# A change to a kernel

A Trainium2 kernel in raw Bass. Each change is traced through the code before it is run; then its result is given, and at the end why.

## The inputs

From the reference program:

~~~python
kernel_name = 'mk_vit_tower_d1_tok_img256_r4_ecae91'
~~~

The reference program's inputs, by name, type and shape:

~~~text
x: float32 [32, 64, 64, 1]
L0_tok_p_w: float32 [3, 32]
L0_tok_p_b: float32 [32]
L0_tok_fw1: float32 [4, 32, 32, 12, 12, 2]
L0_tok_fw2: float32 [4, 32, 32, 12, 12, 2]
L0_tok_w_w: float32 [4, 32, 32]
L0_tok_w_b: float32 [4, 32]
L0_tok_bn_g: float32 [4, 32]
L0_tok_bn_b: float32 [4, 32]
L0_tok_q_w: float32 [32, 1]
L0_tok_q_b: float32 [1]
L0_attn_W_qkv: float32 [192, 64]
L0_attn_b_qkv: float32 [192]
L0_attn_kln_w: float32 [16, 1, 4]
L0_attn_kln_b: float32 [16, 1, 4]
L0_attn_vln_w: float32 [16, 1, 4]
L0_attn_vln_b: float32 [16, 1, 4]
L0_attn_W_proj: float32 [64, 64]
L0_attn_b_proj: float32 [64]
L0_ffn_Wr: float32 [64, 64]
L0_ffn_br: float32 [64]
L0_ffn_W1: float32 [64, 64, 128]
L0_ffn_b1: float32 [64, 128]
L0_ffn_W2: float32 [64, 128, 64]
L0_ffn_b2: float32 [64, 64]
~~~

## The kernel

This version passes the check below. Parts that the changes do not touch are left out, as marked.

~~~python
import concourse.bass as bass
from concourse import mybir
from contextlib import ExitStack
import numpy as np
B, S, CH, LAYERS = 32, 64, 32, 4
QG, JN = 4, 8
KX, KY = 24, 12
KG = KX // QG
GM = KG * KY * 2
NPIX = S * S
CW = 512
NC = NPIX // CW
YF = KY * 2
XB = 4
MK = 6
MSTEPS = KG * KY // MK
EPS = 1e-5
EXPERTS, TOKENS = 64, B * S
SLOT_TILES = 2 * TOKENS // 128 + EXPERTS
PCOLS = 128 + 3
def constants():
    f = np.float64
# ... lines 23 to 53 left out
    grid = np.stack([np.repeat(lin, S), np.tile(lin, S), np.ones(NPIX, np.float32)])
    mask = np.kron(np.eye(16), np.ones((4, 4))) / S
    iota = np.tile(np.arange(64), (128, 1))
# ... lines 57 to 62 left out
def vit_tower(nc, x, lift_w, fw1, fw2, w_w, scales, q_w, q_b, W_qkv, b_qkv, kln_w, kln_b, vln_w, vln_b,
              W_proj, b_proj, Wr, br, wexp, b2, c_tri, c_pid, c_fy, c_fx, c_tx, c_ty, c_ident, c_avg, c_grid, c_mask, c_iota,
              c_f1, c_f2, c_gs,
              slots_x, slots_y, pixels_out, spectra_x, spectra_y, out):
    fp32 = mybir.dt.float32
    ALU = mybir.AluOpType
    ACT = mybir.ActivationFunctionType
    ctx = ExitStack()
    with ctx:
        def sb(name, shape, dt=fp32):
            return ctx.enter_context(nc.sbuf_tensor(name, shape, dt))
        def sem(name):
            return ctx.enter_context(nc.semaphore(name))
        big = sb("big", [128, JN, NPIX])
        modes = sb("modes", [128, B * GM])
        wmode = sb("wmode", [128, CH, GM])
        work = sb("work", [128, 8896])
        xmode = modes[:, :].rearrange("p (b f) -> p b f", b=B)
        z1t = modes[0:96, 0:2048].rearrange("p (s n) -> p s n", s=4)
        vch = work[:, 0:2048].rearrange("p (s n) -> p s n", s=4)
        vt = work[:, 2048:4096].rearrange("p (s n) -> p s n", s=4)
        cy_ = work[:, 4096:5632]
        dx_ = work[:, 5632:7168]
        xj = work[:, 8320:8896]
        xrow = work[0:4, 0:4608]
        xin = work[:, 4608:5632].rearrange("p (n y) -> p n y", n=B // 2)
        xk = work[0:64, 5632:7168]
        xs_ = work[0:96, 7168:7360].rearrange("p (m f) -> p m f", m=8)
        gsum = work[:, 7360:7504]
        f1, f2 = work[:, 7504:7600], work[0:64, 7600:7648].rearrange("p (a f) -> p a f", a=2)
        gspec = work[0:12, 7648:7792]
        typix = modes[0:103, 2048:4096].rearrange("p (s n) -> p s n", s=2)
        z1mix = modes[0:103, 0:2048].rearrange("p (s n) -> p s n", s=4)
        ymode = work[:, 0:4608].rearrange("p (b f) -> p b f", b=B)
        wring = work[:, 4608:7680].rearrange("p (s m c) -> p s m c", s=2, c=128)
        xslot = work[:, 7680:8896].rearrange("p (s n) -> p s n", s=2)
        xring = xslot[:, :, 32:].rearrange("p s (m t b) -> p s m t b", m=MK, t=3)
        z1 = work[:, 4608:6144]
        yq = work[:, 6144:6720]
        stats = work[:, 8064:8448].rearrange("p (n s) -> p n s", s=6)
        yp = work[:, 7488:8064]
        yt = work[0:96, 6720:7488]
        wflat = wmode[:, :, :].rearrange("p o f -> p (o f)")
        flat = big[:, :, :].rearrange("p j n -> p (j n)")
        pos = [0]
        def tail(n, rows=128):
            pos[0] += n
            return flat[0:rows, pos[0] - n:pos[0]]
        TT = 16
        res = tail(1024)
        xn, xc, sq = tail(1024), tail(2048), tail(2048)
        red, red2, red3 = tail(512), tail(512), tail(512)
        kv = tail(2048)
        xt, rt = tail(2048, 65), tail(2048, 65)
        qt, kvm, ct = tail(2048, 64), tail(2048, 64), tail(2048, 64)
        gl, lg, comb = tail(1024), tail(1024), tail(1024)
        mx, ixf, gate = tail(128), tail(128), tail(64)
        acc = tail(1024)
        first, second, chosen = tail(1024), tail(1024), tail(1024)
        before = tail(17 * 64)
        pos_ = xc[:, 0:1024]
        ntile, base = tail(64), tail(64)
        run = [tail(128), tail(128)]
        slotf, texf = tail(32), tail(1)
        ones_m = tail(128)
        xg = wflat[:, 3072:4096].rearrange("p (s n) -> p s n", s=4)
        xgt = tail(1024).rearrange("p (s n) -> p s n", s=2)
        hid = tail(1024).rearrange("p (s n) -> p s n", s=2)
        yg = tail(512).rearrange("p (s n) -> p s n", s=2)
        ysel = [gl, lg]
        assert pos[0] <= JN * NPIX
        wpos = [0]
        def tailw(n, rows):
            wpos[0] += n
            return modes[0:rows, wpos[0] - n:wpos[0]]
        wqkv, wproj, wroute = tailw(192, 65), tailw(64, 65), tailw(64, 65)
        b2all, mask, iota, lnwb = tailw(64, 64), tailw(64, 64), tailw(64, 128), tailw(256, 128)
        tri, pid = tailw(128, 128), tailw(1, 128)
        wt = wflat[:, 0:3072].rearrange("p (s k n) -> p s k n", s=4, k=4)
        qscaled = sb("qscaled", [128, 32])
        shift = work[:, 8192:8320]
        proj = work[:, 0:8192].rearrange("p (j h n) -> p j h n", j=JN, h=2)
        ixs = sb("ixs", [128, 128], mybir.dt.uint32)
        slot = sb("slot", [128, 32], mybir.dt.uint32)
        texp = sb("texp", [1, 128], mybir.dt.int32)
        fy, fx = sb("fy", [128, 48]), sb("fx", [128, 48])
        tx, ty = sb("tx", [96, 256]), sb("ty", [96, 256])
        ident, avg = sb("ident", [128, 128]), sb("avg", [128, 128])
        liftx = work[0:4, 7792:7920]
        liftg = work[0:12, 7920:8048]
        liftt = sb("liftt", [128, 7])
        lmix = sb("lmix", [7, 128])
        params = sb("params", [128, LAYERS, PCOLS])
        cur = sb("cur", [128, PCOLS])
        bn = sb("bn", [128, 16])
        qcol = sb("qcol", [128, 32])
        qb = sb("qb", [128, 1])
        qbias = sb("qbias", [128, 1])
        banks = [ctx.enter_context(nc.psum_tensor(f"bank{i}", [128, 512], fp32)) for i in range(8)]
        PA, PB, PC, PD = banks[0:2], banks[2:4], banks[4:6], banks[6:8]
        consts_in = sem("consts_in")
        zeroed = sem("zeroed")
        a_full, b_full, c_full, d_full = sem("a_full"), sem("b_full"), sem("c_full"), sem("d_full")
        a_free, b_free, c_free, d_free = sem("a_free"), sem("b_free"), sem("c_free"), sem("d_free")
        first_in, rows_in, pix_in = sem("first_in"), sem("rows_in"), [sem("pix_in0"), sem("pix_in1")]
        xs_ready, lmix_ready = sem("xs_ready"), sem("lmix_ready")
        v_ready, v_copied = sem("v_ready"), sem("v_copied")
        v_free = sem("v_free")
        x_sent, x_in = sem("x_sent"), sem("x_in")
        y_sent = sem("y_sent")
        pads_clear = sem("pads_clear")
        w_in, w_used = sem("w_in"), sem("w_used")
        cur_ready = sem("cur_ready")
        ring_clear = sem("ring_clear")
        exp_dve, exp_act = sem("exp_dve"), sem("exp_act")
        y_done = sem("y_done")
        yq_in, yp_ready = sem("yq_in"), sem("yp_ready")
        stat_done = sem("stat_done")
        bn_chain, bn_mm, bn_sq, bn_done = sem("bn_chain"), sem("bn_mm"), sem("bn_sq"), sem("bn_done")
        pool_past, dve_past, pe_past = sem("pool_past"), sem("dve_past"), sem("pe_past")
        out_sent, q_prep = sem("out_sent"), sem("q_prep")
        tail_in, ones_set, tail_chain = sem("tail_in"), sem("ones_set"), sem("tail_chain")
        pixels_sent, res_in, xn_ready, xt_full, xt_ready = sem("pixels_sent"), sem("res_in"), sem("xn_ready"), sem("xt_full"), sem("xt_ready")
        var_ready, std_ready = sem("var_ready"), sem("std_ready")
        kv_full, q_full, qt_ready, kv_taken, kv_ready = (sem("kv_full"), sem("q_full"), sem("qt_ready"),
                                                         sem("kv_taken"), sem("kv_ready"))
        kvm_full, kvm_ready, att_full, rt_ready = sem("kvm_full"), sem("kvm_ready"), sem("att_full"), sem("rt_ready")
        proj_full, gelu_ready, lg_full, lg_taken = sem("proj_full"), sem("gelu_ready"), sem("lg_full"), sem("lg_taken")
        dif_ready, exp_ready, comb_ready = sem("dif_ready"), sem("exp_ready"), sem("comb_ready")
        ct_full, ct_ready, bias_full, acc_ready = sem("ct_full"), sem("ct_ready"), sem("bias_full"), sem("acc_ready")
        slots_zeroed, chosen_ready, tot_full = sem("slots_zeroed"), sem("chosen_ready"), sem("tot_full")
        texf_ready, texr_full, texp_ready, slot_ready = (sem("texf_ready"), sem("texr_full"), sem("texp_ready"),
                                                         sem("slot_ready"))
        scattered = sem("scattered")
        wt_in, xg_in = [sem(f"wt_in{s}") for s in range(4)], [sem(f"xg_in{s}") for s in range(4)]
        yg_out = [sem("yg_out0"), sem("yg_out1")]
        xg_turned, xgt_ready, hid_full, hid_ready = sem("xg_turned"), sem("xgt_ready"), sem("hid_full"), sem("hid_ready")
        yg_full, yg_ready = sem("yg_full"), sem("yg_ready")
        gathered, sum_ready = [sem("gathered0"), sem("gathered1")], sem("sum_ready")
        A0, B0, C0, D0 = 2, 2, 2, 14
        AM, AI, AF = MSTEPS, 32, 64
        BI, BF = 32, 64
        CI, CF = 48, 32
        DI, DF = 48, 16
        AL, BL, CL, DL = AM + AI + AF, BI + BF, CI + CF, DI + DF
        GROUPS = SLOT_TILES // 4
        NFIRST = 16 * (5 + 2 * QG)
        NCONST = 16 * (5 * QG + 6 + 1)
        XJ = 16 * QG
        block = ctx.enter_context(nc.Block())
        @block.sync
        def _(sp):
            sp.dma_start(f1, c_f1).then_inc(first_in, 16)
            for a in range(2):
                sp.dma_start(xin[a * 64:(a + 1) * 64], x.rearrange("(n a) x y o -> a x n (y o)", a=2)[a]).then_inc(first_in, 16)
            sp.dma_start(f2, c_f2.rearrange("(a y) f -> y a f", a=2)).then_inc(first_in, 16)
            sp.dma_start(gspec, c_gs).then_inc(first_in, 16)
            sp.wait_ge(zeroed, 5)
            for g in range(QG):
                r = slice(g * CH, (g + 1) * CH)
                sp.dma_start(liftx[g:g + 1, r], lift_w[0:1, :]).then_inc(first_in, 16)
                sp.dma_start(liftg[g * 3:g * 3 + 3, r], lift_w[1:4, :]).then_inc(first_in, 16)
            def load_weights(l):
                for g in range(QG):
                    fw = (fw1, fw2)[g // 2]
                    k0 = (g % 2) * GM
                    sp.dma_start(wmode[g * CH:(g + 1) * CH, :, :], fw[l, :, :, k0:k0 + GM]).then_inc(w_in, 16)
            def send_spectra(l):
                def send(j):
                    sp.wait_ge(d_free, D0 + l * DL + DI + j * 2 + 4)
                    sp.dma_start(spectra_x[bass.ds(j, 1)].rearrange("a p f -> (a p) f"), xj[:, :]).then_inc(x_sent, 16)
                def fetch(j):
                    sp.wait_ge(x_sent, (l * JN + j + 2) * 16)
                    src = spectra_x[bass.ds(j, 1)].rearrange("a (q c) f -> c (a q) f", q=QG)
                    for g in range(QG):
                        sp.dma_start(xmode[g * CH:(g + 1) * CH, :, :].rearrange("p (q j) f -> p j q f", q=QG)[:, j],
                                     src[:, :, g * GM:(g + 1) * GM]).then_inc(x_in, 16)
                with sp.Fori(0, JN) as j:
                    send(j)
                    fetch(j)
            def send_mixed(j):
                sp.dma_start(spectra_y[bass.ds(j, 1)].rearrange("a p q f -> (a p) q f"),
                             ymode.rearrange("p (q j) f -> p j q f", q=QG)[:, j]).then_inc(y_sent, 16)
            def fetch_mixed(l, j, sent=JN):
                sp.wait_ge(y_sent, (l * JN + sent) * 16)
                src = spectra_y[bass.ds(j, 1)].rearrange("a (g o) q f -> o (a q) g f", g=QG)
                for q in range(QG):
                    sp.dma_start(yq[q * CH:(q + 1) * CH, :].rearrange("p (g f) -> p g f", g=QG),
                                 src[:, q, :, :]).then_inc(yq_in, 16)
            xv = x.rearrange("(q j) (k r) y o -> j k q (r y o)", q=QG, k=4)
            gv = c_grid.rearrange("p (k n) -> k p n", k=4)
            def pixels(j, k):
                sp.dma_start(typix[96:100, k % 2, :], xv[j, k]).then_inc(pix_in[k % 2], 16)
                sp.dma_start(typix[100:103, k % 2, :], gv[k]).then_inc(pix_in[k % 2], 16)
# ... lines 257 to 265 left out
            for dst, src in ((fy, c_fy), (fx, c_fx), (tx, c_tx), (ty, c_ty), (ident, c_ident), (avg, c_avg)):
                sp.dma_start(dst[:, :], src).then_inc(consts_in, 16)
            sp.dma_start(qb[:, :], q_b.rearrange("(a c) -> a c", a=1).broadcast_to([128, 1])).then_inc(consts_in, 16)
            sp.wait_ge(xs_ready, 1)
# ... lines 270 to 279 left out
            def first_group(j, last):
                if not last:
                    sp.wait_ge(yp_ready, j + 1)
                    fetch_mixed(0, j + 1)
                for k in range(2):
                    sp.wait_ge(b_full, B0 + j * 4 + k + 1)
                    pixels(j, k + 2)
                if not last:
                    for k in range(2):
                        sp.wait_ge(b_full, B0 + j * 4 + k + 3)
                        pixels(j + 1, k)
# ... lines 291 to 293 left out
            def rest_of_layer(l):
                sp.wait_ge(a_free, A0 + l * AL + AM + 2)
                send_mixed(0)
                fetch_mixed(l, 0, 1)
                with sp.Fori(1, JN) as j:
                    send_mixed(j)
                with sp.Fori(0, JN - 1) as j:
                    sp.wait_ge(yp_ready, l * JN + j + 1)
                    fetch_mixed(l, j + 1)
            def next_layer(l):
                sp.wait_ge(w_used, l + 1)
                load_weights(l + 1)
                send_spectra(l)
# ... lines 307 to 312 left out
            for dst, src in ((wqkv[0:64, :], W_qkv), (wqkv[64:65, :], b_qkv.rearrange("(a n) -> a n", a=1)),
                             (wproj[0:64, :], W_proj), (wproj[64:65, :], b_proj.rearrange("(a n) -> a n", a=1)),
                             (wroute[0:64, :], Wr), (wroute[64:65, :], br.rearrange("(a n) -> a n", a=1)),
                             (b2all, b2), (mask, c_mask), (iota, c_iota), (tri, c_tri), (pid, c_pid)):
                sp.dma_start(dst, src).then_inc(tail_in, 16)
            for n, src in enumerate((kln_w, vln_w, kln_b, vln_b)):
                sp.dma_start(lnwb[:, n * 64:(n + 1) * 64],
                             src.rearrange("h (a o) d -> a (h o d)", a=1).broadcast_to([128, 64])).then_inc(tail_in, 16)
            sp.wait_ge(b_free, B0 + LAYERS * BL - BF + JN * 2 + 2)
            pv = pixels_out.rearrange("(q j) (h r n) -> r q j h n", q=QG, h=2, r=4)
# ... lines 323 to 329 left out
            def experts(i, s):
                return nc.values_load_multi_w_load_instructions(texp[0:1, bass.ds(i * 16 + s * 4, 8)],
                                                                engines=(mybir.EngineType.SP,), min_val=0,
                                                                max_val=EXPERTS - 1)[1]
            def weights(s, es):
                for k in range(4):
                    sp.dma_start(wt[:, s, k, :], wexp[bass.ds(es[k], 1), :, :].rearrange("e p n -> (e p) n")).then_inc(wt_in[s], 16)
# ... lines 337 to 352 left out
        def _(pool):
# ... lines 354 to 364 left out
            def clear_ring(l):
                pool.sem_inc(pool_past, 1)
                pool.memset(xslot[:, :, 0:32], 0.0).then_inc(pads_clear, 1)
                pool.wait_ge(pads_clear, l + 1)
                pool.sem_inc(pool_past, 1)
                pool.memset(work[:, 4608:7680], 0.0).then_inc(ring_clear, 1)
            pool.wait_ge(x_in, JN * XJ)
            clear_ring(0)
# ... lines 373 to 378 left out
            for n, (dst, value) in enumerate(fills):
                if n:
                    pool.wait_ge(ones_set, n)
                pool.memset(dst, value).then_inc(ones_set, 1)
            pool.wait_ge(slots_zeroed, 32)
            pool.wait_ge(slot_ready, 1)
            for k in range(2):
                for t in range(TT):
                    pool.indirect_dma_start(slots_x, bass.IndirectOffsetOnAxis(ap=slot[:, k * TT + t:k * TT + t + 1], axis=0),
                                            xn[:, t * 64:(t + 1) * 64], None).then_inc(scattered, 16)
            def send(i, s):
                pool.wait_ge(yg_ready, i * 2 + s + 3)
                pool.dma_start(slots_y[bass.ds((i * 2 + s) * 512, 512), :].rearrange("(k p) n -> p k n", k=4),
                               yg[:, s, :].rearrange("p (k n) -> p k n", k=4)).then_inc(yg_out[s], 16)
# ... lines 393 to 403 left out
        def _(act):
            act.wait_ge(consts_in, NCONST)
            def forward(l):
                def apply(j, c):
                    act.wait_ge(v_free, (l * JN + j) * NC + c + 1)
                    act.wait_ge(v_copied, (l * JN + j) * NC + c + 1)
                    act.activation(vch[:, c % 4, :], big[:, j, c * CW:(c + 1) * CW], ACT.Relu, bias=bn[:, 9:10],
                                   scale=bn[:, 8:9]).then_inc(v_ready, 1)
                def cy_out(j, c):
                    act.wait_ge(b_full, B0 + l * BL + BI + j * NC + c + 1)
                    act.activation(cy_.rearrange("p (f x) -> p f x", f=YF)[:, :, c * 8:(c + 1) * 8],
                                   PB[c % 2][:, 0:192].rearrange("p (x f) -> p f x", x=8), ACT.Copy).then_inc(b_free, 1)
                def x_out(j, h):
                    act.wait_ge(d_full, D0 + l * DL + DI + j * 2 + h + 1)
                    dst = xj.rearrange("p (k y r) -> p y k r", k=KX, y=KY)[:, h * 6:h * 6 + 6]
                    act.activation(dst, PD[h][:, 0:288].rearrange("p (y k r) -> p y k r", y=6, k=KX),
                                   ACT.Copy).then_inc(d_free, 1)
                def group(j, last):
                    for c in range(NC):
                        if c < NC - 3:
                            apply(j, c + 3)
                        elif not last:
                            apply(j + 1, c - (NC - 3))
                        if c == 0:
                            act.wait_ge(c_free, C0 + l * CL + CI + j * 4 + 2)
                        cy_out(j, c)
                    act.wait_ge(x_sent, (l * JN + j + 1) * 16)
                    x_out(j, 0)
                    x_out(j, 1)
# ... lines 433 to 437 left out
            def mixing(l):
                act.wait_ge(x_in, (l + 1) * JN * XJ)
                def xs(k, h):
                    act.wait_ge(a_full, A0 + l * AL + k * 2 + h - 1)
                    src = xmode[:, :, bass.ds(k * YF + h * 12, 12)].rearrange("p b (m r) -> p m r b", r=2)
                    act.activation(xring[:, h, :, 0, :], src[:, :, 1, :], ACT.Copy, scale=-1.0).then_inc(exp_act, 1)
                    act.activation(xring[:, h, :, 1, :], src[:, :, 0, :], ACT.Copy).then_inc(exp_act, 1)
                    act.activation(xring[:, h, :, 2, :], src[:, :, 1, :], ACT.Copy).then_inc(exp_act, 1)
                def y_out(k, h):
                    act.wait_ge(a_full, A0 + l * AL + k * 2 + h + 1)
                    dst = ymode[:, :, bass.ds(k * YF + h * 12, 12)].rearrange("p b m -> p m b")
                    act.activation(dst, PA[h][:, 32:416].rearrange("p (m b) -> p m b", b=B), ACT.Copy).then_inc(a_free, 1)
                xs(0, 0)
                with act.Fori(0, KG - 1) as k:
# ... lines 452 to 458 left out
            def inverse(l):
                def z1_out(j, p):
                    if p == 0:
                        act.wait_ge(d_full, D0 + l * DL + j * 6)
                    act.wait_ge(c_full, C0 + l * CL + j * 6 + p + 1)
                    dst = z1.rearrange("p (x f) -> p x f", f=YF)[:, :, p * 4:p * 4 + 4]
                    act.activation(dst, PC[p % 2][:, 0:256].rearrange("p (x f) -> p x f", f=4),
                                   ACT.Copy).then_inc(c_free, 1)
                def u_out(j, c):
                    full, free, P, base = ((a_full, a_free, PA, A0 + l * AL + AM), (b_full, b_free, PB, B0 + l * BL))[c % 2]
                    act.wait_ge(full, base + j * 4 + c // 2 + 1)
                    act.activation(big[:, j, c * CW:(c + 1) * CW], P[(c // 2) % 2][:, :], ACT.Identity,
                                   bias=cur[:, 128:129]).then_inc(free, 1)
                for p in range(6):
                    z1_out(0, p)
                def group(j, last):
                    for c in range(NC):
                        u_out(j, c)
                        if c >= 4 and c < 7 and not last:
                            z1_out(j + 1, 2 * (c - 4))
                            z1_out(j + 1, 2 * (c - 4) + 1)
                with act.Fori(0, JN - 1) as j:
                    group(j, False)
                group(JN - 1, True)
            def norm(l):
                act.wait_ge(bn_sq, 2 * l + 1)
                act.activation(bn[:, 5:6], bn[:, 4:5], ACT.Sqrt).then_inc(bn_sq, 1)
            with act.Fori(0, LAYERS - 1) as l:
                mixing(l)
                act.wait_ge(cur_ready, l + 1)
                act.wait_ge(slots_zeroed, 32)
                inverse(l)
                norm(l)
                act.wait_ge(bn_done, l + 1)
                forward(l)
            mixing(LAYERS - 1)
            act.wait_ge(cur_ready, LAYERS)
            inverse(LAYERS - 1)
            norm(LAYERS - 1)
            act.wait_ge(ring_clear, LAYERS + 1)
            b0 = B0 + LAYERS * BL - BF
            with act.Fori(0, JN) as j:
                for h in range(2):
                    act.wait_ge(v_free, j * NC + (LAYERS - 1) * JN * NC + h * 4 + 8)
                    act.activation(proj[:, j, h, :], PB[h][:, :], ACT.Identity, bias=qbias[:, 0:1]).then_inc(b_free, 1)
            def deviation(n, scale, bias):
                act.wait_ge(var_ready, n)
                act.activation(red3[:, 0:bias], red2[:, 0:bias], ACT.Sqrt, scale=scale).then_inc(std_ready, 1)
            def xt_out(n):
                for b in range(4):
                    act.wait_ge(xt_full, n * 4 + b + 1)
                    act.activation(xt[0:64, b * 512:(b + 1) * 512], (PB + PC)[b][0:64, :], ACT.Copy).then_inc(xt_ready, 1)
            deviation(1, 1.0, TT)
            xt_out(0)
            for b in range(4):
                act.wait_ge(q_full, b + 1)
                act.activation(qt[:, b * 512:(b + 1) * 512], (PC + PD)[b][0:64, :], ACT.Copy).then_inc(qt_ready, 1)
            deviation(2, 1.0 / 3, 512)
            for b in range(2):
                act.wait_ge(proj_full, b + 1)
                act.activation(gl[:, b * 512:(b + 1) * 512], PA[b][:, :], ACT.Gelu).then_inc(gelu_ready, 1)
            deviation(3, 1.0, TT)
            xt_out(1)
            act.wait_ge(dif_ready, 1)
            act.activation(gate[:, 16:32], gate[:, 0:16], ACT.Exp).then_inc(exp_ready, 1)
            def tokens(i, s):
                rows = slots_x[bass.ds((i * 4 + s) * 512, 512), :].rearrange("(k p) n -> p k n", k=4)
                act.dma_start(xg[:, s, :].rearrange("p (k n) -> p k n", k=4), rows).then_inc(xg_in[s], 16)
            def turned(i, s, last=False):
                act.wait_ge(xg_turned, i * 4 + s + 1)
                act.activation(xgt[0:64, s % 2, :], PA[s % 2][0:64, :], ACT.Copy).then_inc(xgt_ready, 1)
                if not last:
                    tokens(i + 1, s)
            def units(i, s):
                act.wait_ge(hid_full, i * 4 + s + 1)
                act.activation(hid[:, s % 2, :], PB[s % 2][:, :], ACT.Relu).then_inc(hid_ready, 1)
            def group(i, s, last, ahead=False):
                if s < 2 or not last:
                    act.wait_ge(hid_full, i * 4 + s + 1)
                    turned(i + (s + 2) // 4, (s + 2) % 4, last or (ahead and s >= 2))
                if s < 3 or not last:
                    act.wait_ge(yg_full, i * 4 + s + 1)
                    units(i + (s + 1) // 4, (s + 1) % 4)
            act.wait_ge(scattered, 32 * 16)
            for s in range(4):
                tokens(0, s)
            turned(0, 0)
            turned(0, 1)
            units(0, 0)
            with act.Fori(0, GROUPS // 4 - 2) as i:
                for s in range(4):
                    group(i, s, False)
# ... lines 551 to 555 left out
        def _(dve):
            for s, n in ((a_free, 2), (b_free, 2), (c_free, 2), (d_free, 2), (v_free, 4), (v_copied, 4),
                         (yg_ready, 2), (hid_ready, 1), (yg_full, 1)):
                dve.sem_inc(s, n)
            def forward(l):
                with dve.Fori(0, JN) as j:
                    for c in range(NC):
                        dve.wait_ge(a_full, A0 + l * AL + AM + AI + j * NC + c + 1)
                        dve.wait_ge(b_full, B0 + l * BL + BI + j * NC + c - 3)
                        dve.tensor_copy(vt[:, c % 4, :], PA[c % 2][:, :]).then_inc(a_free, 1)
                        dve.tensor_copy(big[:, j, c * CW:(c + 1) * CW], vch[:, c % 4, :]).then_inc(v_copied, 1)
                    dve.wait_ge(d_full, D0 + l * DL + DI + j * 2)
                    for n in range(4):
                        dve.wait_ge(c_full, C0 + l * CL + CI + j * 4 + n + 1)
                        dve.tensor_copy(dx_[:, n * 384:(n + 1) * 384], PC[n % 2][:, 0:384]).then_inc(c_free, 1)
            def mixing(l):
# ... lines 572 to 574 left out
                with dve.Fori(0, KG) as k:
                    for h in range(2):
                        dve.wait_ge(a_full, A0 + l * AL + k * 2 + h - 1)
                        for g in range(QG):
                            r = slice(g * CH, (g + 1) * CH)
                            src = wmode[r, :, bass.ds(k * YF + h * 12, 12)].rearrange("p o m -> p m o")
                            dve.tensor_copy(wring[r, h, :, r], src).then_inc(exp_dve, 1)
                dve.wait_ge(exp_dve, (l + 1) * MSTEPS * QG)
                dve.sem_inc(w_used, 1)
            def first_mix():
                dve.wait_ge(a_full, A0 + AM)
                dve.tensor_copy(z1mix[96:103].rearrange("p s (k n) -> p (s k) n", k=4),
                                lmix[:, :].unsqueeze(1).to_broadcast([7, 16, 128])).then_inc(lmix_ready, 1)
                dve.tensor_copy(typix[0:96].rearrange("p s (k n) -> p (s k) n", k=4),
                                ty[:, :].unsqueeze(1).to_broadcast([96, 8, 256])).then_inc(lmix_ready, 1)
            def inverse(l):
                def yt_out(j, n):
                    if n == 0:
                        dve.wait_ge(c_full, C0 + l * CL + j * 6)
                    dve.wait_ge(d_full, D0 + l * DL + j * 6 + n + 1)
                    dve.tensor_copy(yt[:, n * 384:(n + 1) * 384], PD[n][0:96, 0:384]).then_inc(d_free, 1)
                def z1t_out(j, s):
                    dve.wait_ge(d_full, D0 + l * DL + j * 6 + 2 + s + 1)
                    dve.tensor_copy(z1t[:, s, :], PD[s % 2][0:96, :]).then_inc(d_free, 1)
                def take(j, c):
                    free, base = ((a_free, A0 + l * AL + AM), (b_free, B0 + l * BL))[c % 2]
                    dve.wait_ge(free, base + j * 4 + c // 2 + 3)
                    dve.bn_stats(stats[:, bass.ds(j * NC + c, 1), :],
                                 big[:, j, c * CW:(c + 1) * CW]).then_inc(stat_done, 1)
                def regroup(j):
                    dve.wait_ge(yq_in, (l * JN + j + 1) * XJ)
                    dve.wait_ge(d_full, D0 + l * DL + j * 6 - 4)
                    dve.sem_inc(dve_past, 1)
                    dve.tensor_copy(yp.rearrange("p (y k f) -> p k y f", y=KY // 2, k=KX),
                                    yq.rearrange("p (k y f) -> p k y f", k=KX, y=KY // 2)).then_inc(yp_ready, 1)
# ... lines 610 to 612 left out
                def group(j, last):
# ... lines 614 to 624 left out
                    take(j, 3)
                    if not last:
                        yt_out(j + 1, 1)
                    for c in range(4, NC):
# ... lines 629 to 632 left out
            def norm(l):
                n = [0]
                def step(ins):
                    n[0] += 1
                    ins.then_inc(bn_chain, 1)
                    dve.wait_ge(bn_chain, l * 8 + n[0])
                dve.wait_ge(stat_done, (l + 1) * JN * NC)
                dve.sem_inc(dve_past, 1)
                dve.bn_aggr(bn[:, 0:2], stats[:, :, :]).then_inc(bn_mm, 1)
                dve.wait_ge(bn_mm, l * 4 + 2)
                step(dve.tensor_copy(bn[:, 2:3], PD[0][:, 0:1]))
                step(dve.tensor_tensor(bn[:, 3:4], bn[:, 0:1], bn[:, 2:3], ALU.subtract))
                step(dve.tensor_tensor(bn[:, 3:4], bn[:, 3:4], bn[:, 3:4], ALU.mult))
                dve.tensor_tensor(bn[:, 3:4], bn[:, 3:4], bn[:, 1:2], ALU.add).then_inc(bn_mm, 1)
                dve.wait_ge(bn_mm, l * 4 + 4)
                dve.tensor_scalar(bn[:, 4:5], PD[0][:, 1:2], EPS, None, ALU.add).then_inc(bn_sq, 1)
                dve.wait_ge(bn_sq, 2 * l + 2)
                step(dve.reciprocal(bn[:, 6:7], bn[:, 5:6]))
                step(dve.tensor_tensor(bn[:, 8:9], bn[:, 6:7], cur[:, 129:130], ALU.mult))
                step(dve.tensor_tensor(bn[:, 7:8], bn[:, 2:3], bn[:, 8:9], ALU.mult))
                step(dve.tensor_tensor(bn[:, 9:10], cur[:, 130:131], bn[:, 7:8], ALU.subtract))
                step(dve.tensor_copy(bn[:, 10:11], bn[:, 9:10]))
                dve.sem_inc(bn_done, 1)
            for n, (P, full, free, k) in enumerate(((PA, a_full, a_free, 0), (PA, a_full, a_free, 1),
                                                    (PB, b_full, b_free, 0), (PB, b_full, b_free, 1))):
                dve.wait_ge(full, k + 1)
                dst = xk.rearrange("p (f n a) -> p f n a", f=2 * KX, n=B // 2)[:, :, n * 4:(n + 1) * 4, :]
                dve.tensor_copy(dst, P[k][0:64, 0:384].rearrange("p (n f a) -> p f n a", n=4, f=2 * KX)).then_inc(free, 1)
            dve.wait_ge(c_full, 1)
            dve.tensor_copy(gsum, PC[0][:, 0:GM]).then_inc(c_free, 1)
            dve.wait_ge(c_full, 2)
            dve.tensor_copy(xs_, PC[1][0:96, 0:192].rearrange("p (m f) -> p m f", m=8)).then_inc(c_free, 1)
            dve.wait_ge(c_free, 4)
            dve.sem_inc(xs_ready, 1)
            for n in range(2 * KG):
                k, b = slice((n // 2) * YF, (n // 2 + 1) * YF), slice((n % 2) * 16, (n % 2 + 1) * 16)
                dve.wait_ge(d_full, n + 1)
                dve.tensor_tensor(xmode[:, b, k], PD[n % 2][:, 0:384].rearrange("p (b f) -> p b f", b=16),
                                  gsum[:, k].unsqueeze(1).to_broadcast([128, 16, YF]), ALU.add).then_inc(d_free, 1)
            dve.wait_ge(d_free, 14)
            dve.sem_inc(x_sent, 16)
            dve.sem_inc(x_in, JN * XJ)
            for n in range(2):
                dve.wait_ge(d_full, 13 + n)
                dve.tensor_copy(lmix[:, n * 64:(n + 1) * 64], PD[n][0:7, 0:64]).then_inc(d_free, 1)
            mixing(0)
            first_mix()
            inverse(0)
            norm(0)
            forward(0)
            with dve.Fori(1, LAYERS - 1) as l:
                mixing(l)
                inverse(l)
                norm(l)
                forward(l)
            mixing(LAYERS - 1)
            inverse(LAYERS - 1)
            norm(LAYERS - 1)
            dve.tensor_scalar(qscaled[:, :], qcol[:, :], bn[:, 8:9], None, ALU.mult).then_inc(q_prep, 1)
            dve.tensor_copy(shift[:, :], bn[:, 9:10].to_broadcast([128, 128])).then_inc(q_prep, 1)
            dve.wait_ge(q_prep, 3)
            dve.tensor_scalar(qbias[:, :], PD[0][:, 2:3], qb[:, 0:1], None, ALU.add).then_inc(ring_clear, 1)
            n = [0]
            def step(ins):
                n[0] += 1
                ins.then_inc(tail_chain, 1)
                dve.wait_ge(tail_chain, n[0])
            def spread(a, k):
                return a.unsqueeze(2).to_broadcast([a.shape[0], a.shape[1], k])
            def grouped(a, k):
                return a.rearrange("p (g k) -> p g k", k=k)
            def normalise(src, dst, groups, k, scale, add, turn):
                width = groups * k
                s, c, w = grouped(src, k), grouped(xc[:, 0:width], k), grouped(sq[:, 0:width], k)
                step(dve.tensor_reduce(red[:, 0:groups], s, mybir.AxisListType.X, ALU.add))
                step(dve.tensor_scalar(red[:, 0:groups], red[:, 0:groups], 1.0 / k, None, ALU.mult))
                step(dve.tensor_tensor(c, s, spread(red[:, 0:groups], k), ALU.subtract))
                step(dve.tensor_tensor(w, c, c, ALU.mult))
                step(dve.tensor_reduce(red2[:, 0:groups], w, mybir.AxisListType.X, ALU.add))
                if scale is not None:
                    step(dve.tensor_scalar(red2[:, 0:groups], red2[:, 0:groups], scale, EPS, ALU.mult, ALU.add))
                dve.sem_inc(var_ready, 1)
                dve.wait_ge(std_ready, turn)
                if scale is None:
                    step(dve.tensor_scalar(red3[:, 0:groups], red3[:, 0:groups], add, None, ALU.add))
                step(dve.reciprocal(red3[:, 0:groups], red3[:, 0:groups]))
                step(dve.tensor_tensor(grouped(dst, k), c, spread(red3[:, 0:groups], k), ALU.mult))
            dve.wait_ge(res_in, 64)
            normalise(res, xn, TT, 64, 1.0 / 64, 0.0, 1)
            dve.sem_inc(xn_ready, 1)
            for b in range(4):
                dve.wait_ge(kv_full, b + 1)
                step(dve.tensor_copy(kv[:, b * 512:(b + 1) * 512], (PA + PB)[b][:, :]))
            normalise(kv, kv, 512, 4, None, EPS, 2)
            dve.wait_ge(tail_in, 15 * 16)
            kv3 = kv.rearrange("p (t n) -> p t n", t=TT)
            for n0_, op in ((0, ALU.mult), (1, ALU.add)):
                wb = lnwb[:, n0_ * 128:(n0_ + 1) * 128].unsqueeze(1).to_broadcast([128, TT, 128])
                step(dve.tensor_tensor(kv3, kv3, wb, op))
            dve.sem_inc(kv_ready, 1)
            for q in range(QG):
                dve.wait_ge(kvm_full, q + 1)
                step(dve.tensor_tensor(grouped(kvm[:, q * 512:(q + 1) * 512], 64), grouped((PA + PB)[q][0:64, :], 64),
                                       mask.unsqueeze(1).to_broadcast([64, JN, 64]), ALU.mult))
            dve.sem_inc(kvm_ready, 1)
            for b in range(4):
                dve.wait_ge(att_full, b + 1)
                dve.tensor_tensor(rt[0:64, b * 512:(b + 1) * 512], (PC + PD)[b][0:64, :], xt[0:64, b * 512:(b + 1) * 512],
                                  ALU.add).then_inc(rt_ready, 1)
            step(dve.tensor_tensor(res, res, xn, ALU.add))
            dve.wait_ge(gelu_ready, 2)
            step(dve.tensor_tensor(res, res, gl, ALU.add))
            normalise(res, xn, TT, 64, 1.0 / 64, 0.0, 3)
            dve.sem_inc(xn_ready, 1)
            for b in range(2):
                dve.wait_ge(lg_full, b + 1)
                step(dve.tensor_copy(lg[:, b * 512:(b + 1) * 512], PA[b][:, :]))
            for t in range(TT):
                top = dve.max(mx[:, t * 8:t * 8 + 8], lg[:, t * 64:t * 64 + 64])
            step(top)
            for t in range(TT):
                top = dve.max_index(ixs[:, t * 8:t * 8 + 8], mx[:, t * 8:t * 8 + 8], lg[:, t * 64:t * 64 + 64])
            step(top)
            step(dve.tensor_copy(ixf, ixs[:, :]))
            m8, i8 = grouped(mx, 8), grouped(ixf, 8)
            it = iota.unsqueeze(1).to_broadcast([128, TT, 64])
            f3, s3, c3 = grouped(first, 64), grouped(second, 64), grouped(comb, 64)
            step(dve.tensor_tensor(f3, it, i8[:, :, 0:1].to_broadcast([128, TT, 64]), ALU.is_equal))
            step(dve.tensor_tensor(s3, it, i8[:, :, 1:2].to_broadcast([128, TT, 64]), ALU.is_equal))
            step(dve.tensor_tensor(chosen, first, second, ALU.add))
            dve.sem_inc(chosen_ready, 1)
            step(dve.tensor_tensor(gate[:, 0:16], m8[:, :, 1], m8[:, :, 0], ALU.subtract))
            dve.sem_inc(dif_ready, 1)
            dve.wait_ge(ones_set, 8)
            dve.wait_ge(tot_full, 1)
            for t in range(TT):
                step(dve.tensor_tensor(before[:, (t + 1) * 64:(t + 2) * 64], before[:, t * 64:(t + 1) * 64],
                                       PC[t // 8][:, (t % 8) * 64:(t % 8 + 1) * 64], ALU.add))
            step(dve.tensor_scalar(base, before[:, TT * 64:(TT + 1) * 64], 1.0 / 128, None, ALU.mult))
            step(dve.tensor_tensor(grouped(sq[:, 0:1024], 16), spread(base, 16),
                                   iota[:, 0:16].unsqueeze(1).to_broadcast([128, 64, 16]), ALU.is_gt))
            step(dve.tensor_reduce(ntile, grouped(sq[:, 0:1024], 16), mybir.AxisListType.X, ALU.add))
            step(dve.tensor_copy(run[0][:, 64:128], ntile))
            for k in range(6):
                a, b = run[k % 2], run[(k + 1) % 2]
                step(dve.tensor_tensor(b[:, 64:128], a[:, 64:128], a[:, 64 - 2 ** k:128 - 2 ** k], ALU.add))
            ends = run[0][:, 64:128]
            step(dve.tensor_scalar(sq[:, 0:64], ends, pid[:, 0:1], None, ALU.is_le))
            step(dve.tensor_reduce(texf, sq[:, 0:64], mybir.AxisListType.X, ALU.add))
            step(dve.tensor_scalar(texf, texf, float(EXPERTS - 1), None, ALU.min))
            dve.sem_inc(texf_ready, 1)
            step(dve.tensor_tensor(base, ends, ntile, ALU.subtract))
            step(dve.tensor_scalar(base, base, 128.0, None, ALU.mult))
            for b in range(2):
                step(dve.tensor_tensor(pos_[:, b * 512:(b + 1) * 512], PB[b][:, :], before[:, b * 512:(b + 1) * 512], ALU.add))
            dve.wait_ge(texr_full, 1)
            dve.tensor_copy(texp[0:1, :], PD[0][0:1, 0:128]).then_inc(texp_ready, 1)
            step(dve.tensor_tensor(grouped(pos_, 64), grouped(pos_, 64), base.unsqueeze(1).to_broadcast([128, TT, 64]), ALU.add))
            for n_, hot in enumerate((first, second)):
                step(dve.tensor_tensor(sq[:, 0:1024], pos_, hot, ALU.mult))
                step(dve.tensor_reduce(slotf[:, n_ * TT:(n_ + 1) * TT], grouped(sq[:, 0:1024], 64), mybir.AxisListType.X, ALU.add))
            dve.tensor_copy(slot[:, :], slotf).then_inc(slot_ready, 1)
            dve.wait_ge(exp_ready, 1)
            step(dve.tensor_scalar(gate[:, 32:48], gate[:, 16:32], 1.0, None, ALU.add))
            step(dve.reciprocal(gate[:, 48:64], gate[:, 32:48]))
            step(dve.tensor_tensor(gate[:, 32:48], gate[:, 16:32], gate[:, 48:64], ALU.mult))
            step(dve.tensor_tensor(f3, f3, spread(gate[:, 48:64], 64), ALU.mult))
            step(dve.tensor_tensor(s3, s3, spread(gate[:, 32:48], 64), ALU.mult))
            step(dve.tensor_tensor(comb, first, second, ALU.add))
            dve.sem_inc(comb_ready, 1)
            def outputs(i, s, wait=True):
                dve.wait_ge(yg_full, i * 4 + s + 2)
                if wait:
                    dve.wait_ge(yg_out[s % 2], i * 32 + (s // 2) * 16)
                dve.tensor_copy(yg[:, s % 2, :], PC[s % 2][:, 0:256]).then_inc(yg_ready, 1)
# ... lines 808 to 812 left out
            for b in range(4):
                dve.wait_ge(ct_full, b + 1)
                dve.tensor_copy(ct[:, b * 512:(b + 1) * 512], (PB + PC)[b][0:64, :]).then_inc(ct_ready, 1)
            for b in range(2):
                dve.wait_ge(bias_full, b + 1)
                s_ = slice(b * 512, (b + 1) * 512)
                step(dve.tensor_tensor(acc[:, s_], PD[b][:, :], res[:, s_], ALU.add))
            for b in range(2):
                s_ = slice(b * 512, (b + 1) * 512)
                dve.wait_ge(gathered[b], 16 * 16)
                for k, g0 in ((0, 48), (1, 32)):
                    y = grouped(ysel[k][:, s_], 64)
                    step(dve.tensor_tensor(y, y, spread(gate[:, g0 + b * 8:g0 + b * 8 + 8], 64), ALU.mult))
                    step(dve.tensor_tensor(acc[:, s_], acc[:, s_], ysel[k][:, s_], ALU.add))
                dve.sem_inc(sum_ready, 1)
        @block.tensor
        def _(pe):
# ... lines 830 to 854 left out
            def forward(l):
                fa, fb, fc, fd = A0 + l * AL + AM + AI, B0 + l * BL + BI, C0 + l * CL + CI, D0 + l * DL + DI
                def turn(j, c):
                    pe.wait_ge(v_ready, (l * JN + j) * NC + c + 1)
                    pe.wait_ge(a_free, fa + j * NC + c + 1)
                    for n in range(4):
                        last = pe.transpose(PA[c % 2][:, n * 128:(n + 1) * 128], vch[:, c % 4, n * 128:(n + 1) * 128],
                                            ident[:, :])
                    last.then_inc(a_full, 1)
                def rows(j, c):
                    pe.wait_ge(a_free, fa + j * NC + c + 3)
                    pe.wait_ge(b_free, fb + j * NC + c + 1)
                    for n in range(4):
                        last = pe.matmul(PB[c % 2][:, n * 48:(n + 1) * 48], vt[:, c % 4, n * 128:(n + 1) * 128], fy[:, :],
                                         start=True, stop=True)
                    last.then_inc(b_full, 1)
                    pe.wait_ge(a_full, fa + j * NC + c + 1)
                    pe.sem_inc(v_free, 1)
# ... lines 873 to 888 left out
                def group(j, last):
                    for c in range(NC):
                        rows(j, c)
                        if c < NC - 2:
                            turn(j, c + 2)
                        elif not last:
                            turn(j + 1, c - (NC - 2))
                    columns(j)
# ... lines 897 to 914 left out
            def inverse(l, first):
                dbase = D0 + l * DL
                def spectra(j, n):
                    if n == 0:
                        pe.wait_ge(yp_ready, l * JN + j + 1)
                    pe.wait_ge(d_free, dbase + j * 6 + n + 1)
                    for k in range(3):
                        last = pe.transpose(PD[n][0:96, k * 128:(k + 1) * 128], yp[:, (n * 3 + k) * 96:(n * 3 + k + 1) * 96], ident[:, :])
                    last.then_inc(d_full, 1)
                def columns(j, p):
                    pe.wait_ge(d_free, dbase + j * 6 + p // 3 + 3)
                    pe.wait_ge(c_free, C0 + l * CL + j * 6 + p + 1)
                    pe.matmul(PC[p % 2][:, 0:256], yt[:, p * 128:(p + 1) * 128], tx[:, :], start=True,
                              stop=True).then_inc(c_full, 1)
                def turn(j, s):
                    pe.wait_ge(c_free, C0 + l * CL + j * 6 + 8)
                    pe.wait_ge(d_free, dbase + j * 6 + 2 + s + 1)
                    for k in range(4):
                        g = s * 4 + k
                        last = pe.transpose(PD[s % 2][0:96, k * 128:(k + 1) * 128], z1[:, g * 96:(g + 1) * 96], ident[:, :])
                    last.then_inc(d_full, 1)
# ... lines 936 to 985 left out
            def norm(l):
                pe.wait_ge(bn_mm, l * 4 + 1)
                pe.matmul(PD[0][:, 0:1], avg[:, :], bn[:, 0:1], start=True, stop=True).then_inc(bn_mm, 1)
                pe.wait_ge(bn_mm, l * 4 + 3)
                pe.matmul(PD[0][:, 1:2], avg[:, :], bn[:, 3:4], start=True, stop=True).then_inc(bn_mm, 1)
# ... lines 991 to 1012 left out
            pe.wait_ge(b_free, B0 + LAYERS * BL - BF + JN * 2 + 2)
            def tokens_to_columns(src, banks_, full):
                for t in range(TT):
                    last = pe.transpose(banks_[t // 4][0:64, (t % 4) * 128:(t % 4 + 1) * 128], src[:, t * 64:(t + 1) * 64],
                                        ident[:, :])
                    if t % 4 == 3:
                        last.then_inc(full, 1)
            pe.wait_ge(xn_ready, 1)
            tokens_to_columns(xn, PB + PC, xt_full)
            pe.wait_ge(tail_in, 15 * 16)
            pe.wait_ge(ones_set, 2)
            pe.wait_ge(xt_ready, 4)
# ... lines 1025 to 1074 left out
            pe.matmul(PD[0][0:1, 0:128], texf[:, 0:1], ident[:, :], start=True, stop=True).then_inc(texr_full, 1)
            def turn(i, s):
                pe.wait_ge(xg_in[s], i * 16 + 16)
                pe.sem_inc(pe_past, 1)
                for k in range(4):
                    last = pe.transpose(PA[s % 2][0:64, k * 128:(k + 1) * 128], xg[:, s, k * 64:(k + 1) * 64], ident[:, :])
                last.then_inc(xg_turned, 1)
            def hidden(i, s):
                pe.wait_ge(wt_in[s], i * 64 + 64)
                pe.wait_ge(xgt_ready, i * 4 + s + 1)
                for k in range(4):
                    last = pe.matmul(PB[s % 2][:, k * 128:(k + 1) * 128], wt[:, s, k, 64:192],
                                     xgt[:, s % 2, k * 128:(k + 1) * 128], start=True, stop=True)
                last.then_inc(hid_full, 1)
            def outputs(i, s):
                pe.wait_ge(hid_ready, i * 4 + s + 2)
                pe.wait_ge(yg_ready, i * 4 + s + 1)
                for k in range(4):
                    last = pe.matmul(PC[s % 2][:, k * 64:(k + 1) * 64], hid[:, s % 2, k * 128:(k + 1) * 128],
                                     wt[:, s, k, 0:64], start=True, stop=True)
                last.then_inc(yg_full, 1)
            def group(i, s, last):
                if s < 2 or not last:
                    pe.wait_ge(xgt_ready, i * 4 + s + 1)
                    turn(i + (s + 2) // 4, (s + 2) % 4)
                if s < 3 or not last:
                    pe.wait_ge(hid_ready, i * 4 + s + 1)
                    hidden(i + (s + 1) // 4, (s + 1) % 4)
                outputs(i, s)
# ... lines 1104 to 1120 left out
_INS = ['x', 'L0_tok_p_w', 'L0_tok_p_b', 'L0_tok_fw1', 'L0_tok_fw2', 'L0_tok_w_w', 'L0_tok_w_b', 'L0_tok_bn_g',
# ... lines 1122 to 1124 left out
def kernel(**inputs):
# ... lines 1126 to 1130 left out
    def give(name, a):
        arrays[name] = a
        args.append(nc.dram_tensor(name, a.shape, _mybir.dt.from_np(a.dtype), kind="ExternalInput").ap())
# ... lines 1134 to 1158 left out
    for name in ("slots_x", "slots_y"):
        args.append(nc.dram_tensor(name, (SLOT_TILES * 128, 64), _mybir.dt.float32, kind="Internal").ap())
    args.append(nc.dram_tensor("pixels_out", (B, NPIX), _mybir.dt.float32, kind="Internal").ap())
    args.append(nc.dram_tensor("spectra_x", (JN, QG * CH, QG * GM), _mybir.dt.float32, kind="Internal").ap())
    args.append(nc.dram_tensor("spectra_y", (JN, QG * CH, QG, GM), _mybir.dt.float32, kind="Internal").ap())
    args.append(nc.dram_tensor("out_0", (B, S, S), _mybir.dt.float32, kind="ExternalOutput").ap())
# ... lines 1165 to 1168 left out
~~~

## The check

Each version is built for the chip and then run in the instruction-level simulator with its race detector on. The run must end, and the outputs must be finite and agree with the reference within bounds. A version can fail by a data race, a semaphore race, a deadlock, NaN or inf, wrong values, a read of memory that it has not written, or a refusal by the build. The simulator fills memory that was never written with NaN and refuses most reads of bytes that still belong to an earlier tile.

## Change 1, to the kernel above

~~~diff
--- before.py
+++ after.py
@@ -141,6 +141,7 @@
         wt = wflat[:, 0:3072].rearrange("p (s k n) -> p s k n", s=4, k=4)
         qscaled = sb("qscaled", [128, 32])
         shift = work[:, 8192:8320]
+        wmean = work[0:65, 8320:8352]
         proj = work[:, 0:8192].rearrange("p (j h n) -> p j h n", j=JN, h=2)
         ixs = sb("ixs", [128, 128], mybir.dt.uint32)
         slot = sb("slot", [128, 32], mybir.dt.uint32)
@@ -183,7 +184,7 @@
         out_sent, q_prep = sem("out_sent"), sem("q_prep")
         tail_in, ones_set, tail_chain = sem("tail_in"), sem("ones_set"), sem("tail_chain")
         pixels_sent, res_in, xn_ready, xt_full, xt_ready = sem("pixels_sent"), sem("res_in"), sem("xn_ready"), sem("xt_full"), sem("xt_ready")
-        var_ready, std_ready = sem("var_ready"), sem("std_ready")
+        var_ready, std_ready, sq_ready = sem("var_ready"), sem("std_ready"), sem("sq_ready")
         kv_full, q_full, qt_ready, kv_taken, kv_ready = (sem("kv_full"), sem("q_full"), sem("qt_ready"),
                                                          sem("kv_taken"), sem("kv_ready"))
         kvm_full, kvm_ready, att_full, rt_ready = sem("kvm_full"), sem("kvm_ready"), sem("att_full"), sem("rt_ready")
@@ -511,6 +512,9 @@
             deviation(1, 1.0, TT)
             xt_out(0)
             for b in range(4):
+                act.wait_ge(kv_taken, b + 1)
+                act.activation(sq[:, b * 512:(b + 1) * 512], xc[:, b * 512:(b + 1) * 512], ACT.Square).then_inc(sq_ready, 1)
+            for b in range(4):
                 act.wait_ge(q_full, b + 1)
                 act.activation(qt[:, b * 512:(b + 1) * 512], (PC + PD)[b][0:64, :], ACT.Copy).then_inc(qt_ready, 1)
             deviation(2, 1.0 / 3, 512)
@@ -701,30 +705,40 @@
                 return a.unsqueeze(2).to_broadcast([a.shape[0], a.shape[1], k])
             def grouped(a, k):
                 return a.rearrange("p (g k) -> p g k", k=k)
-            def normalise(src, dst, groups, k, scale, add, turn):
-                width = groups * k
-                s, c, w = grouped(src, k), grouped(xc[:, 0:width], k), grouped(sq[:, 0:width], k)
-                step(dve.tensor_reduce(red[:, 0:groups], s, mybir.AxisListType.X, ALU.add))
-                step(dve.tensor_scalar(red[:, 0:groups], red[:, 0:groups], 1.0 / k, None, ALU.mult))
-                step(dve.tensor_tensor(c, s, spread(red[:, 0:groups], k), ALU.subtract))
+            def over_deviation(dst, groups, k):
+                step(dve.reciprocal(red3[:, 0:groups], red3[:, 0:groups]))
+                step(dve.tensor_tensor(grouped(dst, k), grouped(xc[:, 0:groups * k], k), spread(red3[:, 0:groups], k),
+                                       ALU.mult))
+            def normalise(src, dst, turn):
+                c, w = grouped(xc[:, 0:1024], 64), grouped(sq[:, 0:1024], 64)
+                step(dve.tensor_reduce(red[:, 0:TT], grouped(src, 64), mybir.AxisListType.X, ALU.add))
+                step(dve.tensor_scalar(red[:, 0:TT], red[:, 0:TT], 1.0 / 64, None, ALU.mult))
+                step(dve.tensor_tensor(c, grouped(src, 64), spread(red[:, 0:TT], 64), ALU.subtract))
                 step(dve.tensor_tensor(w, c, c, ALU.mult))
-                step(dve.tensor_reduce(red2[:, 0:groups], w, mybir.AxisListType.X, ALU.add))
-                if scale is not None:
-                    step(dve.tensor_scalar(red2[:, 0:groups], red2[:, 0:groups], scale, EPS, ALU.mult, ALU.add))
+                step(dve.tensor_reduce(red2[:, 0:TT], w, mybir.AxisListType.X, ALU.add))
+                step(dve.tensor_scalar(red2[:, 0:TT], red2[:, 0:TT], 1.0 / 64, EPS, ALU.mult, ALU.add))
                 dve.sem_inc(var_ready, 1)
                 dve.wait_ge(std_ready, turn)
-                if scale is None:
-                    step(dve.tensor_scalar(red3[:, 0:groups], red3[:, 0:groups], add, None, ALU.add))
-                step(dve.reciprocal(red3[:, 0:groups], red3[:, 0:groups]))
-                step(dve.tensor_tensor(grouped(dst, k), c, spread(red3[:, 0:groups], k), ALU.mult))
+                over_deviation(dst, TT, 64)
+            dve.wait_ge(tail_in, 15 * 16)
+            w4 = grouped(wqkv[:, 64:192], 4)
+            step(dve.tensor_reduce(wmean, w4, mybir.AxisListType.X, ALU.add))
+            step(dve.tensor_scalar(wmean, wmean, 0.25, None, ALU.mult))
+            step(dve.tensor_tensor(w4, w4, spread(wmean, 4), ALU.subtract))
             dve.wait_ge(res_in, 64)
-            normalise(res, xn, TT, 64, 1.0 / 64, 0.0, 1)
+            normalise(res, xn, 1)
             dve.sem_inc(xn_ready, 1)
             for b in range(4):
                 dve.wait_ge(kv_full, b + 1)
-                step(dve.tensor_copy(kv[:, b * 512:(b + 1) * 512], (PA + PB)[b][:, :]))
-            normalise(kv, kv, 512, 4, None, EPS, 2)
-            dve.wait_ge(tail_in, 15 * 16)
+                dve.tensor_copy(xc[:, b * 512:(b + 1) * 512], (PA + PB)[b][:, :]).then_inc(kv_taken, 1)
+            for b in range(4):
+                dve.wait_ge(sq_ready, b + 1)
+                step(dve.tensor_reduce(red2[:, b * 128:(b + 1) * 128], grouped(sq[:, b * 512:(b + 1) * 512], 4),
+                                       mybir.AxisListType.X, ALU.add))
+            dve.sem_inc(var_ready, 1)
+            dve.wait_ge(std_ready, 2)
+            step(dve.tensor_scalar(red3[:, 0:512], red3[:, 0:512], EPS, None, ALU.add))
+            over_deviation(kv, 512, 4)
             kv3 = kv.rearrange("p (t n) -> p t n", t=TT)
             for n0_, op in ((0, ALU.mult), (1, ALU.add)):
                 wb = lnwb[:, n0_ * 128:(n0_ + 1) * 128].unsqueeze(1).to_broadcast([128, TT, 128])
@@ -742,7 +756,7 @@
             step(dve.tensor_tensor(res, res, xn, ALU.add))
             dve.wait_ge(gelu_ready, 2)
             step(dve.tensor_tensor(res, res, gl, ALU.add))
-            normalise(res, xn, TT, 64, 1.0 / 64, 0.0, 3)
+            normalise(res, xn, 3)
             dve.sem_inc(xn_ready, 1)
             for b in range(2):
                 dve.wait_ge(lg_full, b + 1)
~~~

### Trace

1. The hunks in order.
 - `wmean = work[0:65, 8320:8352]`: a new name for 32 columns of `work`, on 65 partitions. No allocation grows.
 - `sq_ready`: one new semaphore.
 - ACT: four `ACT.Square` activations between `xt_out(0)` and the `q_full` loop. They read `xc`, write `sq`, wait on `kv_taken` and increment `sq_ready`.
 - DVE: `normalise` is specialised to 16 groups of 64, with `over_deviation` split off. `tail_in` is waited on earlier. Three steps centre `wqkv[:, 64:192]`. The K/V evacuation goes to `xc` with `kv_taken`. `red2` is reduced in four parts after `sq_ready`. EPS is added to `red3`, and `kv` is written by `over_deviation(kv, 512, 4)`.
 - DVE: the third `normalise` call drops its arguments.

2. Who last owned `work[0:65, 8320:8352]`? The columns lie in `xj` (8320:8896), in slot 1 of `xslot` (8288:8896) and in `stats` (8064:8448). `proj` ends at 8192 and `shift` at 8320, so neither touches them. In the last layer `bn_stats` writes all 48 stat slots, 8064 to 8447, which covers 8320:8352. The older `xj` DMA and `xring` accesses must therefore already be ordered before DVE writes there. The last reader is `bn_aggr(...).then_inc(bn_mm, 1)`, followed on DVE by `wait_ge(bn_mm, l * 4 + 2)`. PE increments that semaphore only after its wait for `bn_mm` at `l * 4 + 1`, so the read is complete. The Pool pad memset covers 7680:7712 and 8288:8320, stopping exactly where `wmean` begins; the other covers 4608:7680. No live data is overwritten.

3. Does the earlier `dve.wait_ge(tail_in, 15 * 16)` form a cycle? SP issues 11 DMAs plus 4 for `lnwb`, which is 15 × 16 = 240. They come before `sp.wait_ge(b_free, B0 + LAYERS * BL - BF + JN * 2 + 2)` and the `pixels_out` lines. `res_in` is awaited next on DVE. Its SP lines are partly left out, but the pixels can be sent only after that `b_free` wait, on the same queue. Whatever SP needs before the tail loads was therefore also needed before `res_in`. DVE has by then issued its `ring_clear` increment. The earlier wait asks for nothing new of DVE.

4. Shapes and hazards of the centring. `w4` is [65, 32, 4] and `wmean` [65, 32]; `spread(wmean, 4)` is [65, 32, 4]. The reduce adds over X, the scale is 0.25, and the subtraction writes element over element. All operands are SBUF fp32 starting at partition 0, so the two-input instruction has no quadrant mismatch. The Trainium skill's VectorE page says the DRAIN does not protect a same-engine read-after-write; here each instruction is inside `step`, which waits for its `tail_chain` increment. This closes the RAW on `wmean` and the WAR on `w4`.

5. Can PE read the uncentred `wqkv`? PE has `wait_ge(xn_ready, 1)`, then the transposes, then `wait_ge(tail_in, 240)` and `wait_ge(xt_ready, 4)`. DVE increments `xn_ready` after the centring steps and the first `normalise`. Any K/V matmul after those waits reads the new weights. The matmul lines are left out. `lnwb` holds k 64 then v 64, and `kv` has 128 columns per token, which agrees with columns 64:192 in order.

6. Is centring the weights the same mathematics? Each K/V output is the dot product of 65 entries with one column. Its group mean is the dot product with the mean of four columns. Row 64 is `b_qkv`, and `wmean` has 65 rows, so the bias is centred too. Columns 0:64, used for q, stay. The result is the former `c` up to rounding. The removed 0.25 scaling of `red` and the subtraction have their counterpart in the weights.

7. First `normalise`, turn 1: `red`, `red2` and `red3` use 16 columns, the scale is 1/64 plus EPS, and ACT's `deviation(1, 1.0, TT)` fills 16 columns. `over_deviation(dst, TT, 64)` reads `xc[:, 0:1024]`. The same holds for turn 3. Arithmetic and waits are those of the former branch with `scale` set.

8. K/V hand-off by hand.
 - b = 0: DVE waits `kv_full` ≥ 1, copies PA[0] to `xc[:, 0:512]`, and `kv_taken` becomes 1. ACT waits ≥ 1 and squares 0:512 into `sq`; `sq_ready` becomes 1.
 - b = 2: PB[0] goes to 1024:1536, `kv_taken` 3, `sq_ready` 3.
 - b = 3: 1536:2048, both reach 4.
 The copies target disjoint columns and need no mutual waits. Both semaphores start at zero. The visible incrementer of `kv_taken` is this DVE loop and of `sq_ready` this ACT loop, each on one FIFO queue. The printed passing code has no incrementer of `kv_taken`, so a hidden wait on it would already have stalled that code.

9. WAR on `xc` and `sq`. DVE's final read of `xc` in turn 1 is a `step`, before the first copy. DVE's reduce of `sq` was a `step` too, and ACT reaches `sq` through `kv_taken`. Columns 1024:2048 lie in the old `big`; the DVE copies are behind `res_in` and ACT is behind them. These are ordered.

10. Does DVE see its own unstepped copies before `over_deviation` reads `xc`? It waits for `sq_ready` ≥ 4. ACT's fourth increment comes after `kv_taken` ≥ 4, hence after all four copies complete. That closes the missing `step`. Each reduce of 128 groups writes `red2[:, b * 128:(b + 1) * 128]`, 512 in all, each stepped before `var_ready` becomes 2.

11. Does ACT's new wait close a loop with q? The chain is: PE needs `xt_ready` ≥ 4, given before the squares; K/V lands in PA and PB, and DVE takes it with no wait on ACT. The q matmuls use PC and PD, already emptied by `xt_out(0)`. PE's exact order is left out, but neither order needs `qt_ready` for a K/V bank. ACT then copies q, waits `var_ready` ≥ 2, and writes `red3` with `sqrt(red2 / 3)` over 512 columns. DVE waits for `std_ready` ≥ 2. No cycle appears.

12. PSUM. DVE reads banks 0 to 3 once `kv_full` allows, and ACT reads q from banks 4 to 7. PE reuses PA and PB for `kvm` once `kv_ready` is given; the copies precede it through `sq_ready` and the steps. The squares touch SBUF only. Their operands are fp32 SBUF, and `Square` is an activation the skill's ScalarE page names, with a 1 ulp budget.

13. Weighing. No fault was found. The riskiest new access is `over_deviation(kv, 512, 4)` reading `xc` after unstepped copies, closed by `dve.wait_ge(sq_ready, b + 1)` behind ACT's `kv_taken` waits. The in-place write to `wqkv` is closed by `xn_ready`. The residual risk lies in the left-out PE lines, such as a hidden wait on a `tail_chain` count or a different column order. The forecast is that the version passes.

Verdict before the run: it passes the check (chance of passing: 91 in 100).

### Result

The version passed the check.

## Why change 1 passed

A near version failed with a data race:

~~~text
RaceCondition: Single-core race (core 0)
WRITE(big) without proper synchronization with prior op READ(big) which is PE instruction #4357, but this WRITE is only synchronized with PE instructions through #4344.
Prior Instruction I-6275 :  PE Matmult wait:S[b_free]>=326 out=[dt.float32@bank3_set:[[512, 32], [1, 512]]] in=[dt.float32@big_set+6144:[[32768, 128], [1, 512]], dt.float32@qscaled_set:[[32, 128], [1, 32]]] start_tensor_calc=True stop_tensor_calc=True tile_size=(128, 32) tile_position=(0, 0)  update:S[v_free]++1
[cut]
~~~

From that version to this one:

~~~diff
--- before.py
+++ after.py
@@ -142,4 +142,5 @@
         qscaled = sb("qscaled", [128, 32])
         shift = work[:, 8192:8320]
+        wmean = work[0:65, 8320:8352]
         proj = work[:, 0:8192].rearrange("p (j h n) -> p j h n", j=JN, h=2)
         ixs = sb("ixs", [128, 128], mybir.dt.uint32)
@@ -722,7 +723,7 @@
             dve.wait_ge(tail_in, 15 * 16)
             w4 = grouped(wqkv[:, 64:192], 4)
-            step(dve.tensor_reduce(red[0:65, 0:32], w4, mybir.AxisListType.X, ALU.add))
-            step(dve.tensor_scalar(red[0:65, 0:32], red[0:65, 0:32], 0.25, None, ALU.mult))
-            step(dve.tensor_tensor(w4, w4, spread(red[0:65, 0:32], 4), ALU.subtract))
+            step(dve.tensor_reduce(wmean, w4, mybir.AxisListType.X, ALU.add))
+            step(dve.tensor_scalar(wmean, wmean, 0.25, None, ALU.mult))
+            step(dve.tensor_tensor(w4, w4, spread(wmean, 4), ALU.subtract))
             dve.wait_ge(res_in, 64)
             normalise(res, xn, 1)
~~~

`red` is a slice of `big`. The tail allocations before it, `res`, `xn`, `xc` and `sq`, take 1024 + 1024 + 2048 + 2048 = 6144 columns, so `red` is 6144:6656. The near version put the column means in `red[0:65, 0:32]` after `dve.wait_ge(tail_in, 15 * 16)` but before `dve.wait_ge(res_in, 64)`.

Its message names a PE Matmult reading `big_set+6144`, 512 columns on 128 partitions, with `qscaled`: the last projection, still reading pixels. The printed part of the message does not name the writer, but of the three steps that differ only the reduce and the scaling write `red`, and the reduce comes first. `tail_in` covers the parameter loads, which SP issues before its wait `B0 + LAYERS * BL - BF + JN * 2 + 2` on `b_free`, so it says nothing about those matmuls. The `pixels_out` transfers follow that wait, and `res_in` follows them (partly left out).

The line that keeps this version right is `wmean = work[0:65, 8320:8352]`. No projection operand lies there: `proj` ends at 8192 and `shift` at 8320. The columns last held `stats`, whose reader `bn_aggr` is complete at `dve.wait_ge(bn_mm, l * 4 + 2)`. The deciding rule comes from the code and the message: a write into reused memory needs a wait that covers its last reader on another engine. The other DVE and ACT writes into `big` that the change adds or alters come behind `res_in`.

On a chip. No chip run of this version is shown, and a pass in the simulator leaves that open.

The trace in hindsight. The forecast was right. Step 2 decided it: it traced the former owners of the `wmean` columns and closed them with the `bn_mm` wait. Step 3 treated moving `tail_in` only as a deadlock question; it did not say that the three centring steps now run before `res_in`, which makes the choice of memory critical.

Step 2 is false in "all 48 stat slots": `stats` has 384 / 6 = 64 slots, and JN * NC = 8 * 8 = 64; the range 8064 to 8447 is right. Step 11 is false in saying that `xt_out(0)` empties PC and PD: it reads PB and PC, and PD[0] last held the columns that `norm` and `qbias` read and PD[1] the transposes that `z1t_out` read, all of which DVE had finished with before `res_in`. Step 13 named the unstepped `xc` copies as the riskiest access, while the near run points at the centring scratch.

Steps 3, 5, 8 and 11 rested partly on left-out SP and PE lines. The pass settles, in the simulator, the doubts about a cycle, column order and a hidden wait.

To carry over. When scratch work is moved ahead of a wait in a kernel that reuses a buffer, check the columns of each scratch operand against that buffer's last readers, and whether the waits that remain in front cover them.
